# A change to a kernel

A Trainium2 kernel in raw Bass. Each change is traced through the code before it is run; then its result is given, and at the end why.

## The inputs

From the reference program:

~~~python
kernel_name = 'mk_adaln_d2_jaxref_r8_0af8b9'
~~~

The reference program's inputs, by name, type and shape:

~~~text
L0_attn_x: float32 [4, 1024, 128]
L0_attn_qkv_w: float32 [128, 384]
L0_attn_qkv_b: float32 [384]
L0_attn_out_w: float32 [128, 128]
L0_attn_out_b: float32 [128]
L0_attn_proj: float32 [16, 8, 64]
L0_ffn_Wr: float32 [128, 64]
L0_ffn_br: float32 [64]
L0_ffn_Wup: float32 [64, 128, 32]
L0_ffn_bup: float32 [64, 32]
L0_ffn_Wgate: float32 [64, 128, 32]
L0_ffn_bgate: float32 [64, 32]
L0_ffn_Wdown: float32 [64, 32, 128]
L0_ffn_bdown: float32 [64, 128]
L0_c: float32 [4, 128]
L0_wmod: float32 [128, 768]
L1_attn_W_qkv: float32 [384, 128]
L1_attn_W_out: float32 [128, 128]
L1_attn_b_out: float32 [128]
L1_ffn_w_gate: float32 [352, 128]
L1_ffn_w_up: float32 [352, 128]
L1_ffn_w_down: float32 [128, 352]
L1_c: float32 [4, 128]
L1_wmod: float32 [128, 768]
~~~

## The kernel

This version passes the check below. Parts that the changes do not touch are left out, as marked.

~~~python
from contextlib import ExitStack
import concourse.bass as bass
from concourse import mybir
F32 = mybir.dt.float32
F16 = mybir.dt.float16
BF16 = mybir.dt.bfloat16
U32 = mybir.dt.uint32
ALU = mybir.AluOpType
ACT = mybir.ActivationFunctionType
AX = mybir.AxisListType
ds = bass.ds
P = 128
NB = 4
L = 1024
T = NB * L
ST = 512
NC = L // P
WS = 64.0
NH, HD, MF = 16, 8, 64
E, HH = 64, 32
GS, NG = 64, T // 64
BUDGET = NG * 16
EBLK = E * HH // P
FS = 32768.0
LN_EPS = 1e-5
FIRST = 1
# ... lines 27 to 29 left out
class Chain:
    def __init__(self, eng, sem, turn=None, per=0, first=0):
        self.eng, self.sem, self.turn, self.per, self.n, self.first = eng, sem, turn, per, 0, first
    def __call__(self, ins):
        self.n += 1
        ins.then_inc(self.sem, 1)
        base = 0 if self.turn is None else self.turn * self.per
        self.eng.wait_ge(self.sem, base + self.first + self.n)
    def end(self):
# ... lines 39 to 50 left out
    step(nc.vector.tensor_reduce(mx, blocks(src), AX.X, ALU.max, apply_absolute_value=True))
    step(nc.vector.scalar_tensor_tensor(sc, mx, 1.0 / 6.0, w["tiny"][:, 0:n // 16], ALU.mult, ALU.max))
    return nc.vector.reciprocal(rc, sc)
def fp4_divide(nc, src, n, w):
    return nc.vector.scalar_tensor_tensor(blocks(w["xn"][:, 0:n]), blocks(src), 1.0 - 2.0 ** -24,
                                          by_block(w["rc"][:, 0:n // 16]), ALU.mult, ALU.mult)
def fp4_normalise(nc, step, src, n, w):
    step(fp4_scales(nc, step, src, n, w))
    return fp4_divide(nc, src, n, w)
# ... lines 60 to 66 left out
def fp4_scale(nc, step, dst, n, w):
    xn = w["xn"][:, 0:n]
    step(nc.vector.tensor_tensor(xn, xn, w["m"][:, 0:n], ALU.subtract))
    return nc.vector.tensor_tensor(blocks(dst), blocks(xn), by_block(w["sc"][:, 0:n // 16]), ALU.mult)
SCALE_STEPS = 1
def fp4_quant(nc, step, src, dst, n, w):
    step(fp4_normalise(nc, step, src, n, w))
    step(fp4_grid(nc, step, n, w))
    return fp4_scale(nc, step, dst, n, w)
def program(nc, x, qkv_w, qkv_b, out_w, out_b, proj, Wr, br, Wup, bup, Wgate, bgate, Wdown, bdown,
            c0, wmod0, W_qkv1, W_out1, b_out1, w_gate, w_up, w_down, c1, wmod1, out):
    hidden = nc.dram_tensor("hidden", (P, T // ST, EBLK // 2 * 3, ST), F32, kind="Internal").ap()
    x_t = x.rearrange("b (s p) d -> (b s) p d", p=P)
    out_t = out.rearrange("b (s p) d -> (b s) p d", p=P)
    ctx = ExitStack()
    with ctx:
        def sb(name, shape, dt=F32):
            return ctx.enter_context(nc.sbuf_tensor(name, shape, dt))
# ... lines 85 to 92 stand in the diff
                runs = [n for n in nums if n - 1 not in nums]
                for first in runs:
                    last = next(n for n in nums if n >= first and n + 1 not in nums)
                    nc.gpsimd.sem_clear(range(first, last + 1))
                nc.all_engine_barrier()
            def sem(name):
                taken.append(stage.enter_context(nc.semaphore(name)))
                return taken[-1]
            stage.callback(clear)
            return sem, stand
        banks = ctx.enter_context(nc.psum_tensor("bank", [P, 8, ST], F32))
        bank = [banks[:, i, :] for i in range(8)]
        XT = sb("XT", [P, T])
        Hhi, Hlo = sb("Hhi", [P, T], F16), sb("Hlo", [P, T], F16)
# ... lines 107 to 121 left out
        Wrs = [sb(f"Wrs{j}", [P, E], F16) for j in "hl"]
        brb = sb("brb", [P, E])
        RS = sb("RS", [P, T // 2])
        keys = sb("keys", [P, T // 2])
        F2f = sb("F2", [P, T // 2])
        F2 = F2f[:].bitcast(F16)
# ... lines 128 to 138 left out
        with ExitStack() as tmp:
            sem, stand = scoped(tmp)
            def tb(name, shape, dt=F32):
                return tmp.enter_context(nc.sbuf_tensor("prep_" + name, shape, dt))
# ... lines 143 to 155 left out
            s_ = {n: sem("prep_" + n) for n in names}
            s_x = [sem(f"prep_x{i}") for i in range(NU)]
            n_load = {"mods": 0, "load": 0, "wo": 0}
            N_FIRST, N_CONST = 3, 15
            def upto(eng, name, n):
                if n > 0:
                    eng.wait_ge(s_[name], FIRST + n)
            def cols(u):
                return slice(u * ST, (u + 1) * ST)
            stand(dma=[s_[n] for n in n_load] + s_x)
            with nc.allow_non_contiguous_dma("small transposed weights"), nc.Block() as block:
                @block.sync
                def _(sp):
                    def load(which, dst, src):
                        sp.dma_start(dst, src).then_inc(s_[which], 16)
# ... lines 171 to 215 left out
                def _(act):
# ... lines 217 to 220 left out
                    def inverse_root(u):
# ... lines 222 to 226 left out
                        nc.scalar.activation(rs[u % 4][:], rs[u % 4][:], ACT.Exp, scale=-0.5).then_inc(s_["rs"], 1)
                    def h_high(u):
# ... lines 229 to 231 left out
                        nc.scalar.activation(Hhi[:, cols(u)], xn[u][:], ACT.Identity, bias=mod[:, 0, 0, b:b + 1],
                                             scale=mod[:, 0, 1, b:b + 1]).then_inc(s_["hi"], 1)
# ... lines 234 to 236 left out
                    for u in range(NU):
# ... lines 238 to 240 left out
                        if u == 2:
                            act.wait_ge(s_["mods"], 16 + n_load["mods"])
                            nc.scalar.activation(ce[:], cT[:], ACT.Exp, scale=-1.0).then_inc(s_["ce"], 1)
# ... lines 244 to 285 left out
                def _(dve):
                    step = Chain(dve, s_["dve"], first=FIRST)
                    def columns(u):
                        upto(dve, "xt", u + 1)
                        nc.vector.tensor_copy(XT[:, cols(u)], psT[u % 2]).then_inc(s_["xtd"], 1)
# ... lines 291 to 299 left out
                    def h_low(u):
                        upto(dve, "hi", u + 1)
                        upto(dve, "h", u + 1)
                        nc.vector.tensor_tensor(Hlo[:, cols(u)], hf[u % 4][:], Hhi[:, cols(u)],
                                                ALU.subtract).then_inc(s_["lo"], 1)
                    columns(0)
                    upto(dve, "const", N_FIRST)
                    nc.vector.tensor_tensor(centre_w[:], ident[:], mean_w[:], ALU.subtract).then_inc(s_["cw"], 1)
# ... lines 308 to 342 left out
        SORT_LOCAL = []
# ... lines 344 to 352 left out
        def compare_exchange(dst, src, size, flip):
# ... lines 354 to 356 left out
            first, second = a[:, :, 0:m], a[:, :, m:size]
# ... lines 358 to 362 left out
        def sort_local(dve, a, stepped, base, pads, scores_in, first, last):
            held = HELD if a == 2 else None
            own = slice(a * SORTED_RUN, (a + 1) * SORTED_RUN)
            for i in range(first, last):
# ... lines 367 to 370 left out
                src = RS[:, own] if i == 0 else keys[:, own] if i == held else pads[(i + 1) % 2][:]
                dst = keys[:, own] if i + 1 in (len(SORT_LOCAL), held) else pads[i % 2][:]
                compare_exchange(dst, src, *SORT_LOCAL[i]).then_inc(stepped, 1)
        class Router:
            def __init__(self, tag, tmp, sem):
                def tb(name, shape):
                    return tmp.enter_context(nc.sbuf_tensor(f"{tag}_{name}", shape, F32))
# ... lines 378 to 381 left out
                self.s = {n: sem(f"{tag}_{n}") for n in (
# ... lines 383 to 411 left out
            def inverse_root(self, act, ps, u):
# ... lines 413 to 417 left out
                nc.scalar.activation(self.rs[:], self.rs[:], ACT.Exp, scale=-0.5).then_inc(self.s["rs"], 1)
            def h_high(self, act, s, u):
                act.wait_ge(*self.done(u, "xn"))
                nc.scalar.activation(Hhi[:, s * ST:(s + 1) * ST], self.xn[:], ACT.Identity,
                                     bias=mod[:, 0, 3, s // 2:s // 2 + 1],
                                     scale=mod[:, 0, 4, s // 2:s // 2 + 1]).then_inc(self.s["hi"], 1)
# ... lines 424 to 439 left out
            def h_low(self, dve, s, u):
# ... lines 441 to 443 left out
                nc.vector.tensor_tensor(Hlo[:, own], self.hf[:], Hhi[:, own], ALU.subtract).then_inc(self.s["lo"], 1)
            def less_maximum(self, dve, ps, u):
# ... lines 446 to 454 left out
                nc.vector.tensor_tensor(lg[:], lg[:], self.mx[:].unsqueeze(2).to_broadcast([P, 4, E]),
                                        ALU.subtract).then_inc(self.s["lg"], 1)
# ... lines 457 to 467 left out
        def causal_attention():
            NCH, NU = T // P, T // ST
            with ExitStack() as tmp:
                sem, stand = scoped(tmp)
                def tb(name, shape):
                    return tmp.enter_context(nc.sbuf_tensor("att_" + name, shape, F32))
# ... lines 474 to 496 left out
                s_ = {n: sem("att_" + n) for n in names}
                s_load = {n: sem("att_load_" + n) for n in ("w1", "wq", "ew", "wg", "wr")}
                n_load = dict.fromkeys(s_load, 16)
                rt = Router("att_rt", tmp, sem)
# ... lines 501 to 504 left out
                SORTS = {}
                for a, counts in enumerate(([6, 6, 6, 6, 6, 5, 5, 5], [8, 8, 8, 7, 7, 7], [7, 6, 6, 6])):
                    first = 0
# ... lines 508 to 511 left out
                MERGES = {26: (0, 5), 27: (5, 5)}
                stand(dma=list(s_load.values()))
                with nc.allow_non_contiguous_dma("small transposed weights"), nc.Block() as block:
                    @block.sync
                    def _(sp):
                        def load(which, dst, src):
                            sp.dma_start(dst, src).then_inc(s_load[which], 16)
# ... lines 519 to 551 left out
                    def _(pe):
                        def project(s):
                            cols = slice(s * ST, (s + 1) * ST)
# ... lines 555 to 559 left out
                            for i in range(2):
                                split_mm(nc, psX[i], Wqkv[0][:, i * P:(i + 1) * P], Wqkv[1][:, i * P:(i + 1) * P],
                                         Hhi[:, cols], Hlo[:, cols]).then_inc(s_["qk"], 1)
                        def tokens(t):
                            return slice(t % 4 * P, t % 4 * P + P)
                        def features(t):
# ... lines 566 to 568 left out
                            for i in range(4):
                                for r in range(4):
                                    rows, p = slice(32 * r, 32 * r + 32), 2 * r + i % 2
                                    m = nc.tensor.matmul(psF[r][:, i * P:(i + 1) * P], projbd[rows, p * P:(p + 1) * P],
                                                         (q, k)[i // 2][s % 2][rows, tokens(t)], start=True, stop=True,
                                                         tile_position=(32 * r, 0))
                                    if i == 3:
                                        m.then_inc(s_["f"], 1)
                        def keys_by_token(t):
                            s = t // 4
                            pe.wait_ge(*feats_out(t + 1))
                            for r in range(4):
                                rows = slice(32 * r, 32 * r + 32)
                                m = nc.tensor.matmul(psF[r][:, 0:256], k[s % 2][rows, tokens(t)],
                                                     projbd[rows, 256 * r:256 * r + 256], start=True, stop=True,
                                                     tile_position=(32 * r, 0))
# ... lines 585 to 588 left out
                        def scores(t, g):
                            pe.wait_ge(s_["fe"], FIRST + 4 * t + 2 * g + 2)
                            pe.wait_ge(s_["me"], FIRST + 2 * t + g)
                            pe.wait_ge(s_["mo"], FIRST + 2 * t + g)
                            nc.tensor.matmul(psX[1].rearrange("p (a l) -> p a l", l=P), identb[:],
                                             above[:].unsqueeze(1).to_broadcast([P, 4, P]), start=True, stop=True,
                                             skip_group_check=True)
                            for i in range(4):
                                r = 2 * g + i // 2
                                for half in range(2):
                                    rows = slice(64 * half, 64 * half + 64)
                                    m = nc.tensor.matmul(psX[half][:, i * P:(i + 1) * P], qk[t % 2][rows, r, 2 + i % 2, :],
                                                         qk[t % 2][rows, r, i % 2, :], start=half == 0, stop=True,
                                                         skip_group_check=True)
                                    if i == 3:
                                        m.then_inc(s_["Ao" if half else "Ae"], 1)
                        def state(t):
                            pe.wait_ge(*keys_out(t + 1))
                            pe.wait_ge(s_["vd"], FIRST + t // 4 + 1)
                            for h in range(NH):
                                half, p = h % 2, h // 2
                                m = nc.tensor.matmul(psM[64 * half:64 * half + 64, 256 + p * 32:256 + (p + 1) * 32],
                                                     kt[t % 2][:, h * MF:(h + 1) * MF], v_of(t, h), start=p == 0, stop=True,
                                                     skip_group_check=True, tile_position=(0, 64 * half))
                            m.then_inc(s_["S"], 1)
                        def from_state(t):
                            pe.wait_ge(s_["Sv"], states(t))
                            for g in range(2):
                                for r in range(4):
                                    p = 4 * g + r
                                    nc.tensor.matmul(psO[32 * r:32 * r + 32, g * P:(g + 1) * P],
                                                     Ss[(t - 1) % 2][:, p * 32:(p + 1) * 32], qk[t % 2][:, p // 2, p % 2, :],
                                                     start=g == 0, stop=False, skip_group_check=True,
                                                     tile_position=(0, 32 * r))
                        def from_chunk(t, g):
                            pe.wait_ge(s_["me"], FIRST + 2 * t + g + 1)
                            pe.wait_ge(s_["mo"], FIRST + 2 * t + g + 1)
                            for half in range(2):
                                for r in range(4):
                                    m = nc.tensor.matmul(psO[32 * r:32 * r + 32, g * P:(g + 1) * P],
                                                         v_of(t, 8 * g + 2 * r + half), am[:, g, half, r * P:(r + 1) * P],
                                                         start=t % NC == 0 and g == 0 and half == 0, stop=half == 1,
                                                         skip_group_check=True, tile_position=(0, 32 * r))
# ... lines 632 to 734 left out
                    def _(act):
                        def projected(s):
                            if s > 1:
                                act.wait_ge(s_["kt"], FIRST + 2 * (4 * s - 4))
                            for i, dst in enumerate((q, k)):
                                act.wait_ge(s_["qk"], FIRST + 2 * s + i + 1)
                                nc.scalar.activation(dst[s % 2][:], psX[i], ACT.Identity, bias=bqk[:, i:i + 1],
                                                     scale=1.0 / WS).then_inc(s_["qke"], 1)
# ... lines 743 to 759 left out
                        def outputs(t):
# ... lines 761 to 763 left out
                            nc.scalar.copy(ob[:], psO[:, 0:256]).then_inc(s_["Od"], 1)
                        def finished(t):
                            act.wait_ge(s_["Y"], FIRST + t // 4)
                            act.wait_ge(s_["C"], FIRST + t + 1)
                            nc.scalar.copy(cT[:, t % 4 * P:(t % 4 + 1) * P], psM[:, 0:P]).then_inc(s_["cd"], 1)
                        def gated(s):
                            act.wait_ge(s_["Y"], FIRST + s + 1)
                            act.wait_ge(s_["xu"], FIRST + s)
                            nc.scalar.activation(yt[:], psM, ACT.Identity, bias=ga_bo[:, 0, s // 2:s // 2 + 1],
                                                 scale=mod[:, 0, 2, s // 2:s // 2 + 1]).then_inc(s_["yd"], 1)
# ... lines 774 to 809 left out
                    def _(dve):
# ... lines 811 to 847 left out
                        def add_x(s):
                            cols = slice(s * ST, (s + 1) * ST)
                            dve.wait_ge(s_["yd"], FIRST + s + 1)
                            nc.vector.tensor_tensor(XT[:, cols], XT[:, cols], yt[:], ALU.add).then_inc(s_["xu"], 1)
                        def sort(t, part):
                            if t in SORTS:
                                a, first, n = SORTS[t]
# ... lines 855 to 857 left out
                            if t in MERGES:
                                first, n = MERGES[t]
# ... lines 860 to 867 left out
                        def weights(t):
# ... lines 869 to 891 left out
                            if t in (10, 11):
                                half = slice((t - 10) * E * HH // 2, (t - 9) * E * HH // 2)
# ... lines 894 to 926 left out
                                if s == 1:
                                    dve.wait_ge(s_load["wr"], n_load["wr"])
                                if s > 0:
                                    rt.less_maximum(dve, psM, s - 1)
                            if ph == 3 and s > 0:
                                rt.take_scores(dve, psX[0], s - 1, s - 1)
                            weights(t)
                        values(0)
                        for t in range(NCH):
# ... lines 936 to 942 stand in the diff
            rec, y = [ug[:, 12, :], ug[:, 13, :]], ug[:, 14, :]
            hh = spare[4:8]
            sq, rs, xn, hf = spare[0:4]
            psW, psY, psD = bank[0:4], bank[4:6], bank[6]
            psC, psV = bank[7], bank[6]
            s_W, s_hh, s_dn = ([sem(f"ex_{n}{j}") for j in range(4)] for n in ("W", "hh", "dn"))
            s_pg = [[sem(f"ex_pg{i}{part}") for part in "ab"] for i in range(2)]
            s_pp = sem("ex_pp")
            s_D, s_dd, s_rec, s_y, s_x = (sem("ex_" + n) for n in ("D", "dd", "rec", "y", "x"))
            s_cen, s_sq, s_var, s_ln, s_rs, s_xn, s_h, s_hi, s_lo = (
                sem("ex_" + n) for n in ("cen", "sq", "var", "ln", "rs", "xn", "h", "hi", "lo"))
            def upto(eng, s, n):
                if not isinstance(n, int) or n > 0:
                    eng.wait_ge(s, FIRST + n)
            def tiles(eng, tile):
                tile(0, 0, 0, None)
                route_done(eng, 1)
                with eng.Fori(0, NB - 1) as r:
# ... lines 961 to 963 left out
            def on_sp(sp):
                def load(t, j, part):
                    own = parts[part]
                    sp.dma_start(pg[j % 2][:, own, :], hidden[:, ds(t, 1), 6 * j + own.start:6 * j + own.stop, :].rearrange(
                        "p t k c -> p (t k) c")).then_inc(s_pg[j % 2][part], 16)
                def buffer_used(t, j, part):
                    for i in (2 * part, 2 * part + 1):
                        sp.wait_ge(s_hh[i], FIRST + t * 4 + j + 1)
                route_done(sp, load)
                with sp.Fori(0, NT - 1) as t:
                    for j in range(NJ):
                        for part in range(2):
# ... lines 976 to 981 left out
            def on_pool(pool):
                for t in range(NT):
                    for j in range(NJ):
                        for part in range(2):
                            pool.wait_ge(s_pg[j % 2][part], 16 + 16 * (t * 2 + j // 2 + 1))
                            u, g = (pg[j % 2][:, 3 * part + i, :] for i in (1, 2))
                            nc.gpsimd.tensor_tensor(u, u, g, ALU.mult).then_inc(s_pp, 1)
            def on_pe(pe):
# ... lines 990 to 997 left out
                def tile(t, j, b, before):
                    cols = ds(t * ST, ST)
                    if before is None:
                        route_done(pe, 0)
                    for k in range(EBLK + AHEAD):
                        if k < EBLK:
                            upto(pe, s_hh[k % 4], t * 4 + k // 4)
                            nc.tensor.matmul(psW[k % 4][:, :], spread[:, k, :], F2[:, cols], start=True,
                                             stop=True).then_inc(s_W[k % 4], 1)
                        if k == 1:
                            upto(pe, s_dd, t)
                            upto(pe, s_ln, t - 1)
                            nc.tensor.matmul(psD[:, :], ones16[:], F2[:, cols], start=True,
                                             stop=True).then_inc(s_D, 1)
                            upto(pe, s_y, t)
                            for i in range(2):
                                nc.tensor.matmul(psY[j][:, :], bd[i][:], F2[:, cols], start=i == 0,
                                                 stop=False)
                        if k >= AHEAD:
                            n = k - AHEAD
                            upto(pe, s_hh[n % 4], t * 4 + n // 4 + 1)
                            nc.tensor.matmul(psY[j][:, :], Wd[:, n, :], hh[n % 4][:], start=False,
                                             stop=n == EBLK - 1).then_inc(s_dn[n % 4], 1)
                        if before is not None and k == 5:
                            centre(t - 1)
# ... lines 1023 to 1028 stand in the diff
            def on_act(act):
                def normal(t, b):
                    upto(act, s_cen, t + 1)
                    nc.scalar.activation(sq[:], psC[:, :], ACT.Square).then_inc(s_sq, 1)
                    upto(act, s_var, t + 1)
                    nc.scalar.activation(rs[:], psV[:, :], ACT.Ln, bias=eps_ln[:]).then_inc(s_ln, 1)
                    upto(act, s_ln, t + 1)
                    nc.scalar.activation(rs[:], rs[:], ACT.Exp, scale=-0.5).then_inc(s_rs, 1)
                    upto(act, s_xn, t + 1)
                    act.nop(nofuse=True)
                    nc.scalar.activation(Hhi[:, ds(t * ST, ST)], xn[:], ACT.Identity,
                                         bias=mod[:, 1, 0, ds(b, 1)],
                                         scale=mod[:, 1, 1, ds(b, 1)]).then_inc(s_hi, 1)
                def tile(t, j, b, before):
                    if before is not None:
                        normal(t - 1, before)
# ... lines 1045 to 1047 left out
            def on_dve(dve):
# ... lines 1049 to 1056 left out
                def h_low(t):
# ... lines 1058 to 1060 left out
                    nc.vector.tensor_tensor(Hlo[:, own], hf[:], Hhi[:, own], ALU.subtract).then_inc(s_lo, 1)
                def tile(t, j, b, before):
                    cols = ds(t * ST, ST)
                    for k in range(EBLK):
# ... lines 1065 to 1072 left out
                                                ALU.mult).then_inc(s_hh[k % 4], 1)
                        if k == 1:
                            upto(dve, s_D, t + 1)
                            nc.vector.tensor_scalar(rec[0][:], psD[:, :], FS * 1e-6, WS, ALU.add,
                                                    ALU.mult).then_inc(s_dd, 1)
                        if k in (2, 4, 6, 8):
                            part = slice((k // 2 - 1) * P, k // 2 * P)
                            upto(dve, s_dd, t + 1)
                            nc.vector.reciprocal(rec[1][:, part], rec[0][:, part]).then_inc(s_rec, 1)
                        if before is not None and k == 13:
# ... lines 1083 to 1088 stand in the diff
                    upto(dve, s_y, t + 1)
                    nc.vector.scalar_tensor_tensor(XT[:, cols], y[:], mod[:, 0, 5, ds(b, 1)],
                                                   XT[:, cols], ALU.mult, ALU.add).then_inc(s_x, 1)
                tiles(dve, tile)
                normalise(NT - 1, NB - 1)
                h_low(NT - 1)
            return on_sp, on_pe, on_act, on_dve, on_pool, s_pg[0] + s_pg[1]
        def route():
            ITEMS = T // ST * EBLK
            SHIFTS = (27, 23, 19, 15, 11, 7, 3, 0)
# ... lines 1099 to 1102 left out
            NU_, NGT, NM, NOFF = 9, 6, 4, 4
# ... lines 1104 to 1107 left out
            slot = lambda m: m % EBLK // 2 * 3 + m % 2
            W = T // 2
            with ExitStack() as tmp:
                sem, stand = scoped(tmp)
                def tb(name, shape, dt=F32):
                    return tmp.enter_context(nc.sbuf_tensor("so_" + name, shape, dt))
                other = tb("other", [P, W])
# ... lines 1115 to 1119 left out
                key = [keys, tb("key1", [P, W])]
# ... lines 1121 to 1124 left out
                from_v = tb("from_v", [P, W])
                scr = bank[7]
                G, lo, pre, gm, chosen = (scr[:, 32 * i:32 * i + n] for i, n in enumerate((32, 1, 32, 32, 32)))
                cg, cg16, need = tb("cg", [P, 1]), tb("cg16", [P, 1], F16), tb("need", [P, 1])
                ends, nd = tb("ends", [P, 16], F16), tb("nd", [P, 16])
# ... lines 1130 to 1132 left out
                same_e = tb("same_e", [P, P], F16)
                swap = tb("swap", [P, P], F16)
                ug = tb("ug", [P, NU_ + NGT, ST])
                u, g = [ug[:, i, :] for i in range(NU_)], [ug[:, NU_ + i, :] for i in range(NGT)]
                off = [tb(f"off{i}", [P, 2, ST]) for i in range(NOFF)]
                made = [tb(f"made{i}", [P, ST]) for i in range(NM)]
                psU, psG = bank[1:4], bank[4:7]
                s_U, s_G, s_u, s_g, s_made = (sem(f"so_{n}") for n in ("U", "G", "u", "g", "made"))
                s_store = [sem(f"so_store{i}") for i in range(NM)]
                s_off = [sem(f"so_off{i}") for i in range(NOFF)]
                fhi, flo = tb("fhi", [P, W], F16), tb("flo", [P, W], F16)
# ... lines 1144 to 1151 stand in the diff
                pads = [tb(f"pad{i}", [P, SORTED_RUN]) for i in range(2)]
                s_sort, s_held = sem("so_sort"), sem("so_held")
                def gate_taken(eng, m):
                    if m >= BY_DVE or m >= 0 and put_off(m):
# ... lines 1156 to 1171 stand in the diff
                            eng.wait_ge(s_store[i], 16 + 16 * (kept(ITEMS) // NM))
                        for i in range(NOFF):
                            eng.wait_ge(s_off[i], 16 + 16 * (puts(ITEMS) // NOFF))
                        what(0, 0, 0)
                        what(0, 0, 1)
                        what(0, 1, 0)
                        what(0, 1, 1)
                    elif eng is nc.tensor:
# ... lines 1180 to 1191 stand in the diff
                    def _(pool):
                        step = Chain(pool, s_pc, first=FIRST)
                        for m in (below, same_half, first_half, same_e, swap, zero32):
                            step(nc.gpsimd.memset(m[:], 0.0))
                        step(nc.gpsimd.iota(kk[:], pattern=[[1, 16]], base=0, channel_multiplier=0,
                                            allow_small_or_imprecise_dtypes=True))
                        a, z = slice(0, E), slice(E, P)
                        step(nc.gpsimd.memset(first_half[a, z], 1.0))
                        for h, o in ((a, z), (z, a)):
                            step(nc.gpsimd.memset(same_half[h, h], 1.0))
                            step(nc.gpsimd.memset(below[h, h], 1.0))
                            step(nc.gpsimd.affine_select(out=below[h, h], in_=below[h, h], compare_op=ALU.is_gt,
                                                         fill=0.0, base=0, pattern=[[1, E]], channel_multiplier=-1))
                            step(nc.gpsimd.memset(swap[h, o], 1.0))
                            step(nc.gpsimd.affine_select(out=swap[h, o], in_=swap[h, o], compare_op=ALU.is_equal,
                                                         fill=0.0, base=0, pattern=[[-1, E]], channel_multiplier=1))
                            step(nc.gpsimd.memset(same_e[h, :], 1.0))
                            step(nc.gpsimd.affine_select(out=same_e[h, :], in_=same_e[h, :], compare_op=ALU.is_equal,
                                                         fill=0.0, base=0, pattern=[[0, 2], [-1, E]],
# ... lines 1211 to 1223 left out
                    def _(act):
                        rt.square(act, bank[0], 0)
                        rt.inverse_root(act, bank[7], 0)
                        rt.h_high(act, LAST, 0)
                        rt.exponent(act, 0)
                        for m in range(ITEMS):
                            k, n = m % EBLK, m - BY_DVE
# ... lines 1231 to 1240 left out
                            nc.scalar.activation(to_u, psU[m % 3][:, :], ACT.Silu, bias=bu[:, k:k + 1],
                                                 scale=1.0 / WS).then_inc(s_u, 1)
                            if n >= 0 or put_off(m):
                                act.wait_ge(s_G, FIRST + m + 1)
                                act.wait_ge(s_u, FIRST + m + 1)
                                if not put_off(m) and kept(m) - kept(BY_DVE) >= NGT:
                                    act.wait_ge(s_made, FIRST + kept(m) - NGT + 1)
                                nc.scalar.activation(to_g, psG[m % 3][:, :], ACT.Identity,
                                                     bias=bg[:, k:k + 1]).then_inc(s_g, 1)
                            if n == AHEAD + IN_ROUNDS - 1:
# ... lines 1251 to 1263 stand in the diff
                        def store(first, last):
                            for m in range(first, last):
                                tile = hidden[:, m // EBLK, :, :]
                                if put_off(m):
                                    i = puts(m)
                                    sp.wait_ge(s_g, FIRST + copies(m + 1))
                                    sp.dma_start(tile[:, slot(m):slot(m) + 2, :], off[i % NOFF][:]).then_inc(
                                        s_off[i % NOFF], 16)
                                else:
# ... lines 1273 to 1277 left out
                        sp.dma_start(other[0:E, :], key[1][E:P, :]).then_inc(s_sw, 16)
                        sp.dma_start(other[E:P, :], key[1][0:E, :]).then_inc(s_sw, 16)
# ... lines 1280 to 1282 left out
                    def _(pe):
                        rt.centre(pe, bank[0], LAST, 0)
                        rt.variance(pe, bank[7], 0)
                        def up_and_gate(first, last):
                            for m in range(first, last):
                                tile, k = m // EBLK, m % EBLK
                                cols, w = slice(tile * ST, tile * ST + ST), slice(k * P, k * P + P)
                                if m > 2:
                                    pe.wait_ge(s_u, FIRST + m - 2)
                                split_mm(nc, psU[m % 3][:, :], Wu[0][:, w], Wu[1][:, w], Hhi[:, cols],
                                         Hlo[:, cols]).then_inc(s_U, 1)
                                gate_taken(pe, m - 3)
                                split_mm(nc, psG[m % 3][:, :], Wg[0][:, w], Wg[1][:, w], Hhi[:, cols],
                                         Hlo[:, cols]).then_inc(s_G, 1)
# ... lines 1297 to 1314 left out
                        nc.tensor.matmul(bank[0][:, 96:128], same_half[:], eq[:], start=True, stop=True).then_inc(s_pe, 1)
                        up_and_gate(at, at + 1)
                        pe.wait_ge(s_sel, FIRST + 1)
                        nc.tensor.matmul(bank[0][:, 128:160], same_e[:], sel[:], start=True, stop=True).then_inc(s_ne, 1)
                        up_and_gate(at + 1, at + 7)
                        pe.wait_ge(s_cg, FIRST + 1)
                        nc.tensor.matmul(bank[0][:, 160:161], same_e[:], cg16[:], start=True, stop=True).then_inc(s_cgt, 1)
                        up_and_gate(at + 7, at + 9)
                        pe.wait_ge(s_ends, FIRST + 1)
                        nc.tensor.matmul(bank[0][:, 176:192], swap[:], ends[:], start=True, stop=True).then_inc(s_ofs, 1)
# ... lines 1325 to 1327 left out
                    def _(dve):
# ... lines 1329 to 1377 left out
                        nc.vector.drain().then_inc(s_top, 1)
# ... lines 1379 to 1392 left out
                        for r in range(ROUNDS):
# ... lines 1394 to 1399 left out
                            step(nc.vector.scalar_tensor_tensor(ok[:], bank[0][:, 0:16], float(BUDGET), th[:],
# ... lines 1401 to 1406 left out
                        step(nc.vector.tensor_reduce(h01[:], bank[0][:, 0:64], AX.X, ALU.add))
                        step(nc.vector.tensor_tensor_scan(cum[:], bank[0][:, 96:128], zero32[:], 0.0, ALU.add, ALU.add))
                        step(nc.vector.tensor_tensor(cum[:], cum[:], bank[0][:, 96:128], ALU.subtract))
                        step(nc.vector.scalar_tensor_tensor(pre, bank[0][:, 64:96], h01[:], cum[:], ALU.add, ALU.add))
# ... lines 1411 to 1414 left out
                        nc.vector.tensor_reduce(vv[:, 0:1], gm, AX.X, ALU.min).then_inc(s_vh, 1)
                        dve.wait_ge(s_ne, FIRST + 1)
                        step(nc.vector.tensor_reduce(ne[:], bank[0][:, 128:160], AX.X, ALU.add))
                        dve.wait_ge(s_vh, FIRST + 1)
                        dve.wait_ge(s_vo, FIRST + 32)
                        step(nc.vector.tensor_reduce(v[:], vv[:], AX.X, ALU.min))
                        step(nc.vector.tensor_scalar(key[0][:], RS[:], v[:], None, ALU.is_gt, ALU.add, accum_out=cg[:]))
                        nc.vector.tensor_reduce(cg16[:], cg[:], AX.X, ALU.max).then_inc(s_cg, 1)
                        step(nc.vector.tensor_scalar(key[1][:], RS[:], v[:], None, ALU.is_equal))
                        dve.wait_ge(s_cgt, FIRST + 1)
                        step(nc.vector.scalar_tensor_tensor(need[:], ne[:], float(GS), bank[0][:, 160:161], ALU.mult,
                                                            ALU.subtract))
                        step(nc.vector.tensor_tensor_scan(other[:], key[1][:], key[1][:], 0.0, ALU.add, ALU.max))
                        run = other[:].rearrange("p (c t) -> p c t", t=P)
                        nc.vector.tensor_reduce(ends[:], run[:, :, P - 1:P], AX.X, ALU.max).then_inc(s_ends, 1)
                        step(nc.vector.tensor_tensor(key[0][:], other[:], key[1][:], ALU.mult))
                        nc.vector.scalar_tensor_tensor(from_v[:], RS[:], v[:], RS[:], ALU.is_ge, ALU.mult)
                        dve.wait_ge(s_ofs, FIRST + 1)
# ... lines 1433 to 1451 stand in the diff
            EPS = 1e-6
            NT, CH = T // ST, ST // P
            with ExitStack() as tmp:
                sem, stand = scoped(tmp)
                def tb(name, shape):
                    return tmp.enter_context(nc.sbuf_tensor("la_" + name, shape, F32))
                qT = tb("qT", [P, T])
                kt = [tb(f"kt{i}", [P, 2, P]) for i in range(4)]
                vt = [tb(f"vt{i}", [P, 2, P + 1]) for i in range(4)]
# ... lines 1461 to 1464 left out
                names = ("one", "kv", "k", "v", "acc", "q", "qd", "kvd", "kT", "kTd", "M", "Md", "nd", "dn", "rd", "at",
                         "t", "ot", "x", "cen", "sq", "var", "ln", "rs", "xn", "h")
                s_ = {n: sem("la_" + n) for n in names}
                psKV, psQ, psA, psN, psS, psT, psC = bank[0:2], bank[2], bank[3], bank[4], bank[5], bank[6], bank[7]
                def upto(eng, name, n):
                    if n > 0:
                        eng.wait_ge(s_[name], FIRST + n)
# ... lines 1472 to 1475 left out
                with nc.Block() as block:
# ... lines 1477 to 1481 left out
                    def _(pe):
# ... lines 1483 to 1498 left out
                        def queries(t):
                            upto(pe, "ln", max(0, t - t % 2 - 3 + t % 2))
                            upto(pe, "qd", t)
                            cols = slice(t * ST, (t + 1) * ST)
                            split_mm(nc, psQ, W1[0][:, 0:P], W1[1][:, 0:P], Hhi[:, cols], Hlo[:, cols]).then_inc(s_["q"], 1)
# ... lines 1504 to 1511 left out
                        def products(t):
# ... lines 1513 to 1520 left out
                            m.then_inc(s_["nd"], 1)
# ... lines 1522 to 1575 left out
                    def _(act):
# ... lines 1577 to 1581 left out
                        def turned(b):
                            upto(act, "kT", b + 1)
                            upto(act, "M", b - 1)
                            nc.scalar.copy(kvT[b % 2][:, 0:P], psS[:, 0:P]).then_inc(s_["kTd"], 1)
                        def gated(t):
                            upto(act, "t", t + 1)
                            upto(act, "x", t - 1)
                            nc.scalar.activation(ot[t % 2][:], psT, ACT.Identity, bias=ga_bo[:, 1, t // 2:t // 2 + 1],
                                                 scale=mod[:, 1, 2, t // 2:t // 2 + 1]).then_inc(s_["ot"], 1)
# ... lines 1591 to 1594 left out
                        def inverse_root(t):
# ... lines 1596 to 1599 left out
                            nc.scalar.activation(rs[:], rs[:], ACT.Exp, scale=-0.5).then_inc(s_["rs"], 1)
                        def modulated(t):
                            b = t // 2
                            upto(act, "xn", t + 1)
                            nc.scalar.activation(H32[:, t * ST:(t + 1) * ST], xn[:], ACT.Identity,
                                                 bias=mod[:, 1, 3, b:b + 1], scale=mod[:, 1, 4, b:b + 1]).then_inc(s_["h"], 1)
# ... lines 1606 to 1699 left out
        def fp4_network():
            CH = ST // P
            NT = T // ST
            with ExitStack() as tmp:
                sem, stand = scoped(tmp)
                def tb(name, shape, dt=F32):
                    return tmp.enter_context(nc.sbuf_tensor("ff_" + name, shape, dt))
# ... lines 1707 to 1720 left out
                s_hs, s_T1, s_xq, s_T2, s_e2, s_GU, s_sg, s_m, s_T3, s_e3, s_hq, s_Y, s_xo, s_T4, s_e4, s_out, s_dve = (
                    sem("ff_" + n) for n in ("hs", "T1", "xq", "T2", "e2", "GU", "sg", "m", "T3", "e3", "hq", "Y", "xo",
                                             "T4", "e4", "out", "dve"))
                s_xn, s_hn, s_round, s_grid = (sem("ff_" + n) for n in ("xn", "hn", "round", "grid"))
                def upto(eng, s, n):
                    if not isinstance(n, int) or n > 0:
                        eng.wait_ge(s, FIRST + n)
# ... lines 1728 to 1732 left out
                with nc.Block() as block:
# ... lines 1734 to 1805 left out
                    def _(act):
                        def take_h(t):
                            upto(act, s_T1, t)
                            nc.scalar.copy(hs[:], H32[:, t * ST:(t + 1) * ST]).then_inc(s_hs, 1)
                        def take_x(t):
                            upto(act, s_T2, t + 1)
                            upto(act, s_GU, t * CH)
                            nc.scalar.copy(xqT[:], psX[:, :]).then_inc(s_e2, 1)
# ... lines 1814 to 1817 left out
                        def take_hidden(t, k, ps):
# ... lines 1819 to 1821 left out
                            nc.scalar.copy(hqT[0:n, k, :], ps[0:n, :]).then_inc(s_e3, 1)
                        def take_out(t):
                            upto(act, s_T4, t + 1)
                            act.wait_ge(s_out, 16 + t * 16)
                            nc.scalar.copy(ot[:].rearrange("p c d -> p (c d)"), psX[:, :]).then_inc(s_e4, 1)
# ... lines 1827 to 1920 left out
                    def _(pool):
                        for t in range(NT - 1):
                            w, n = work_h[t % 2], CH * I_FF
                            pool.wait_ge(s_round, FIRST + t + 1)
                            nc.gpsimd.tensor_tensor(w["xn"][:], w["xn"][:], w["m"][:], ALU.subtract).then_inc(s_grid, 1)
# ... lines 1926 to 1945 left out
def kernel(**inputs):
# ... lines 1947 to 1952 left out
    for name in _INS:
        a = _np.ascontiguousarray(inputs[name])
        arrays[f"in_{name}_dram"] = a
        args.append(nc.dram_tensor(f"in_{name}_dram", a.shape, _mybir.dt.from_np(a.dtype), kind="ExternalInput").ap())
    for i, (shape, dtype) in enumerate(_OUTS):
        dt = _mybir.dt.from_np(_np.dtype(dtype))
        args.append(nc.dram_tensor(f"out_{i}_dram", shape, dt, kind="ExternalOutput").ap())
# ... lines 1960 to 1962 left out
~~~

## The check

Each version is built for the chip and then run in the instruction-level simulator with its race detector on. The run must end, and the outputs must be finite and agree with the reference within bounds. A version can fail by a data race, a semaphore race, a deadlock, NaN or inf, wrong values, a read of memory that it has not written, or a refusal by the build. The simulator fills memory that was never written with NaN and refuses most reads of bytes that still belong to an earlier tile.

## Change 1, to the kernel above

~~~diff
--- before.py
+++ after.py
@@ -85,8 +85,9 @@
         def scoped(stage):
             taken = []
             def stand(dma=()):
-                for h in taken:
-                    nc.sync.sem_inc(h, 16 if h in dma else FIRST)
+                engines = (nc.sync, nc.scalar, nc.vector, nc.gpsimd, nc.tensor)
+                for i, h in enumerate(taken):
+                    engines[i % len(engines)].sem_inc(h, 16 if h in dma else FIRST)
                 nc.all_engine_barrier()
             def clear():
                 nums = sorted(h.num for h in taken)
@@ -936,7 +937,7 @@
                             chunk(t)
                         divide(NCH - 1)
                         add_x(NU - 1)
-        def experts(sem, ug, spare, route_done):
+        def experts(sem, ug, spare, route_done, beside):
             NT, AHEAD, NJ = T // ST, 2, EBLK // 4
             pg = [ug[:, 6 * i:6 * i + 6, :] for i in range(2)]
             parts = (slice(0, 3), slice(3, 6))
@@ -1023,6 +1024,8 @@
                         if before is not None and k == 8:
                             upto(pe, s_dd, t + 1)
                             variance(t - 1)
+                        if before is None:
+                            beside(pe, k)
                 tiles(pe, tile)
                 centre(NT - 1)
                 variance(NT - 1)
@@ -1083,6 +1086,8 @@
                             normalise(t - 1, before)
                         if before is not None and k == EBLK - 1:
                             h_low(t - 1)
+                        if before is None:
+                            beside(dve, k)
                     upto(dve, s_rec, t * 4 + 4)
                     upto(dve, s_dn[3], t * 4 + 4)
                     nc.vector.tensor_tensor(y[:], psY[j][:, :], rec[1][:], ALU.mult).then_inc(s_y, 1)
@@ -1144,8 +1149,8 @@
                 s_pc, s_dve, s_top = sem("so_pc"), sem("so_dve"), sem("so_top")
                 s_sw, s_cnt, s_tot = sem("so_sw"), sem("so_cnt"), sem("so_tot")
                 s_eq, s_pe, s_sel, s_ne = (sem("so_" + n) for n in ("eq", "pe", "sel", "ne"))
-                s_fl, s_fd, s_vh, s_vo, s_cg, s_cgt, s_ends, s_ofs, s_f = (
-                    sem("so_" + n) for n in ("fl", "fd", "vh", "vo", "cg", "cgt", "ends", "ofs", "f"))
+                s_fl, s_fd, s_vh, s_vo, s_cg, s_cgt, s_ends, s_ofs, s_f, s_le = (
+                    sem("so_" + n) for n in ("fl", "fd", "vh", "vo", "cg", "cgt", "ends", "ofs", "f", "le"))
                 N_MASKS = 22
                 last, LAST = NB - 1, T // ST - 1
                 rt = Router("so_rt", tmp, sem)
@@ -1156,16 +1161,57 @@
                         eng.wait_ge(s_g, FIRST + copies(m + 1))
                     elif m >= 0:
                         eng.wait_ge(s_made, FIRST + kept(m + 1))
-                s_f2 = [sem(f"so_f2{i}") for i in range(2)]
-                def f2_cols(act, half, part):
-                    cols = slice(half * W // 2, (half + 1) * W // 2)
-                    src, s = ((fhi, s_f), (flo, s_fl))[part]
-                    act.wait_ge(s, FIRST + half + 1)
-                    for h in range(2):
-                        dst = F2[E * part:E * part + E, half * T // 2:(half + 1) * T // 2].rearrange(
-                            "p (c a t) -> p c a t", a=2, t=P)
-                        act.dma_start(dst[:, :, h, :], src[E * h:E * h + E, cols].rearrange(
-                            "p (c t) -> p c t", t=P)).then_inc(s_f2[half], 16)
+                PIECES = ((0, ST), (ST, W))
+                s_P, s_F = sem("so_P"), sem("so_F")
+                def choose(dve, i):
+                    first, end = PIECES[i]
+                    chunks = slice(first // P, end // P)
+                    nc.vector.tensor_tensor(other[:, first:end].rearrange("p (c t) -> p c t", t=P),
+                                            key[0][:, first:end].rearrange("p (c t) -> p c t", t=P),
+                                            nd[:, chunks].unsqueeze(2).to_broadcast([P, (end - first) // P, P]),
+                                            ALU.is_le).then_inc(s_le, 1)
+                def scores(dve, i):
+                    cols = slice(*PIECES[i])
+                    dve.wait_ge(s_le, FIRST + i + 1)
+                    nc.vector.tensor_tensor(other[:, cols], other[:, cols], from_v[:, cols], ALU.mult).then_inc(s_fd, 1)
+                def low_parts(dve, i):
+                    cols = slice(*PIECES[i])
+                    dve.wait_ge(s_f, FIRST + i + 1)
+                    nc.vector.scalar_tensor_tensor(flo[:, cols], other[:, cols], FS, fhi[:, cols], ALU.mult,
+                                                   ALU.subtract).then_inc(s_fl, 1)
+                def high_parts(act, i):
+                    cols = slice(*PIECES[i])
+                    act.wait_ge(s_fd, FIRST + i + 1)
+                    nc.scalar.activation(fhi[:, cols], other[:, cols], ACT.Identity, scale=FS).then_inc(s_f, 1)
+                def to_experts(pe, n):
+                    i = 0 if n < 2 else 1
+                    pe.wait_ge(s_f, FIRST + i + 1)
+                    pe.wait_ge(s_fl, FIRST + i + 1)
+                    if n > 1:
+                        pe.wait_ge(s_F, FIRST + n - 1)
+                    for part, src in enumerate((fhi, flo)):
+                        out = slice(E * part, E * part + E)
+                        for h in range(2):
+                            rows = slice(E * h, E * h + E)
+                            m = nc.tensor.matmul(
+                                bank[6 + n % 2][out, :].rearrange("p (c a t) -> p c a t", a=2, t=P)[:, :, h, :],
+                                same_e[rows, out], src[rows, n * ST // 2:(n + 1) * ST // 2].rearrange(
+                                    "p (c t) -> p c t", t=P), start=True, stop=True, skip_group_check=True,
+                                tile_position=(E * h, E * part))
+                    m.then_inc(s_P, 1)
+                def taken(act, n):
+                    act.wait_ge(s_P, FIRST + n + 1)
+                    nc.scalar.copy(F2[:, n * ST:(n + 1) * ST], bank[6 + n % 2]).then_inc(s_F, 1)
+                def beside(eng, k):
+                    if eng is nc.vector:
+                        if k == 1:
+                            choose(eng, 1)
+                        if k == 3:
+                            scores(eng, 1)
+                        if k == 7:
+                            low_parts(eng, 1)
+                    elif k >= EBLK - 4:
+                        to_experts(eng, k - EBLK + 6)
                 def route_done(eng, what):
                     if eng is nc.sync:
                         for i in range(NM):
@@ -1180,12 +1226,14 @@
                         if what == 0:
                             eng.wait_ge(s_u, FIRST + ITEMS)
                             eng.wait_ge(s_g, FIRST + copies(ITEMS))
-                        eng.wait_ge(s_f2[what], FIRST + 64)
+                            to_experts(eng, 0)
+                            to_experts(eng, 1)
+                        eng.wait_ge(s_F, FIRST + (1 if what == 0 else T // ST))
                     elif eng is nc.vector and what == 0:
                         eng.wait_ge(s_made, FIRST + kept(ITEMS))
                 ex_sp, ex_pe, ex_act, ex_dve, ex_pool, s_pg = experts(
                     sem, ug, [t[:] for t in (rt.sq, rt.rs, rt.xn, pads[0], *made)],
-                    route_done)
+                    route_done, beside)
                 stand(dma=s_store + s_off + s_pg)
                 with nc.allow_low_precision("counts up to 2048, exact in float16"), nc.Block() as block:
                     @block.gpsimd
@@ -1251,13 +1299,12 @@
                                 act.wait_ge(s_vh, FIRST + 1)
                                 act.dma_start(vv[0:E, 1:2], vv[E:P, 0:1]).then_inc(s_vo, 16)
                                 act.dma_start(vv[E:P, 1:2], vv[0:E, 0:1]).then_inc(s_vo, 16)
-                        for i in range(2):
-                            cols = slice(i * W // 2, (i + 1) * W // 2)
-                            act.wait_ge(s_fd, FIRST + i + 1)
-                            nc.scalar.activation(fhi[:, cols], other[:, cols], ACT.Identity, scale=FS).then_inc(s_f, 1)
-                            f2_cols(act, i, 0)
-                        for i in range(2):
-                            f2_cols(act, i, 1)
+                        high_parts(act, 0)
+                        for n in range(2):
+                            taken(act, n)
+                        high_parts(act, 1)
+                        for n in range(2, T // ST):
+                            taken(act, n)
                         ex_act(act)
                     @block.sync
                     def _(sp):
@@ -1433,19 +1480,10 @@
                         nc.vector.tensor_scalar(nd[E:P, :], bank[0][E:P, 176:192], -1.0, need[E:P, :], ALU.mult, ALU.add)
                         nc.vector.tensor_scalar(nd[0:E, 1:16], bank[0][0:E, 176:191], -1.0, need[0:E, :], ALU.mult, ALU.add)
                         step(nc.vector.tensor_scalar(nd[0:E, 0:1], need[0:E, :], 1.0, None, ALU.mult))
-                        number = key[0][:].rearrange("p (c t) -> p c t", t=P)
                         step(nc.vector.tensor_scalar(nd[:], nd[:], 0.0, None, ALU.max))
-                        for half in range(2):
-                            cols, chunks = slice(half * W // 2, (half + 1) * W // 2), slice(8 * half, 8 * half + 8)
-                            step(nc.vector.tensor_tensor(run[:, chunks, :], number[:, chunks, :],
-                                                         nd[:, chunks].unsqueeze(2).to_broadcast([P, 8, P]), ALU.is_le))
-                            step(nc.vector.tensor_tensor(other[:, cols], other[:, cols], from_v[:, cols], ALU.mult))
-                            nc.vector.drain().then_inc(s_fd, 1)
-                        for half in range(2):
-                            cols = slice(half * W // 2, (half + 1) * W // 2)
-                            dve.wait_ge(s_f, FIRST + half + 1)
-                            nc.vector.scalar_tensor_tensor(flo[:, cols], other[:, cols], FS, fhi[:, cols], ALU.mult,
-                                                           ALU.subtract).then_inc(s_fl, 1)
+                        choose(dve, 0)
+                        scores(dve, 0)
+                        low_parts(dve, 0)
                         route_done(dve, 0)
                         ex_dve(dve)
         def linear_attention(H32):
~~~

### Trace

1. The diff, hunk by hunk.
 - `stand`: the starting `sem_inc` of each semaphore now rotates over five engines.
 - `experts` takes `beside`. It is called on PE and DVE at every `k` of tile 0 only.
 - Semaphores: `s_le`, `s_P`, `s_F` are new; the two `s_f2` go.
 - `f2_cols` (DMA into `F2`) is replaced by `choose`, `scores`, `low_parts`, `high_parts`, `to_experts`, `taken`. They touch `other`, `key[0]`, `from_v`, `nd`, `fhi`, `flo`, `F2`, `same_e` and banks 6 and 7.
 - `route_done` on PE calls `to_experts` 0 and 1, then waits on `s_F`.
 - The ACT tail and the DVE tail use the new helpers.

2. `stand`. Could an increment race with a stage's wait? Each engine issues its `sem_inc` and then joins `nc.all_engine_barrier()`, still the last line of `stand`. Every later wait or DMA increment follows that barrier. The previous stage's `clear` also ends in a barrier. Values stay 16 for `dma` handles and 1 otherwise. This closes.

3. Space and names. No SBUF or PSUM tensor is added, and semaphores grow by one net. The new `taken` lives in `route`; the list of that name is local to `scoped`. `run` is still defined for `ends`. No clash is printed.

4. Column mapping. T = 4096, W = 2048, `PIECES` = (0,512),(512,2048). Piece 0 uses `nd[:, 0:4]` and piece 1 `nd[:, 4:16]`, matching 4 and 12 chunks of 128. Tile n reads source columns 256n to 256n+255. Tiles 0 and 1 end at 512, inside piece 0; tile 2 starts at 512 and tile 7 ends at 2048. Output index `(c a t)` places source row half h, chunk c at column 256c+128h, as the old DMA did.

5. Do the matmuls copy exactly? `same_e[h, :]` is filled with 1 and then kept where p equals the column modulo 64, so `same_e[rows, out]` is a 64×64 identity. Operands are float16, with K = 64 and M = 64. Each output is one float16 value plus zeros in fp32, and ACT writes it back as float16. The high part lands in partitions 0-63 and the low part in 64-127, as before. Values hold.

6. DVE chain. `choose(dve, 0)` follows a stepped `nd` write. `from_v` has no increment of its own, but later instructions on the same in-order queue were stepped before it is read. `scores(0)` waits `s_le` ≥ 2 and gives `s_fd` = 2. ACT makes `fhi` and gives `s_f` = 2; `low_parts(0)` waits for it and gives `s_fl` = 2. Piece 1 runs at k = 1, 3 and 7 with waits `s_le` ≥ 3 and `s_f` ≥ 3. `other[:, 512:2048]` is not read by ACT until `s_fd` = 3. Expert scratch is in `ug`, `made`, `pads[0]` and router tiles, so `other`, `key[0]` and `from_v` survive.

7. First use of banks 6 and 7. Bank 7 held `scr` (`pre`, `gm`, `chosen`), all DVE work before `low_parts(0)`; `to_experts` waits `s_fl` ≥ 2, which is later on DVE. Bank 6 was `psG[2]`. PE waits `s_g` for all copies, and the last items go through ACT, so `gate_taken` waits on `s_g` for `m >= BY_DVE`. Earlier readers were awaited at each bank reuse. This closes.

8. Does `psD` collide with bank 6? At k = 1 PE writes `psD`, after `s_F` ≥ 2, so `taken(0)` has finished. At k = 12 `to_experts(2)` overwrites bank 6. DVE reads `psD` at its k = 1 and waits `s_dd` at k = 2 before later `hh` work. PE at k = 12 has waited for `s_hh[2]` of block 10, so the read is complete. The old value is free.

9. PE loop. EBLK = 16 and AHEAD = 2, so k runs 0 to 17. k = 12 gives n = 2 and k = 17 gives n = 7: six calls. n = 2 waits `s_F` ≥ 2, n = 3 ≥ 3, n = 7 ≥ 7, the last meaning `taken(5)` has released bank 7. `route_done(pe, 1)` waits `s_F` ≥ 9, which `taken(7)` gives. Later `psC` and `psD` writes follow that.

10. Is there a wait cycle? PE at k = 12 needs `s_fl` = 3, from DVE k = 7. DVE there needs `s_W` and `s_dn` blocks that PE has issued and the `s_pg` and `s_pp` counts, plus ACT's `high_parts(1)`. That needs `taken(1)`, whose `s_P` = 3 PE gave before tile 0. ACT then takes 2 to 7 as PE produces them. Printed tile 0 ACT work begins with `if before is not None`, so nothing there is awaited. No cycle.

11. PE against PE. The calls for h = 0 and h = 1 use `tile_position=(0, …)` and `(64, …)` and write disjoint columns of the same bank and partitions, with no wait between. Is that ordered? The Trainium skill's PSUM page says that two TensorE writes from different row tiles of one tiling mode into one bank × quadrant raise a collision on the chip. Its TensorE page says matmuls start and end in program order, though row tiles overlap. So this is a real hazard on silicon. The check is a simulator run: the values at disjoint columns do not depend on the overlap, both writes sit on one queue, and `start=True` on each leaves no accumulation to lose. Whether the detector treats row tiles as concurrent is not shown. This stays open as a possible B.

12. Operand legality. Row start 64 and column start 64 match the operands' start partitions. The output of 256 strided fp32 columns stays in one bank, and ACT reads 512 fp32 of PSUM into SBUF. GpSimd is not involved. Legal.

13. Weighing. Counts, banks, mapping and waits close. The riskiest new access is the `to_experts` write into bank 6 at k = 12, closed by `upto(pe, s_hh[n % 4], ...)` following DVE's wait on `s_dd`. The one open danger is the pair of row tiles in one bank, which would surface as a PSUM conflict if the detector models it. The forecast is a pass, with B as the main alternative.

Verdict before the run: it passes the check (chance of passing: 66 in 100).

### Result

The version failed with a data race.

~~~text
PsumBankConflict: PSUM bank conflict (core 0): PE WRITE(bank) and the earlier PE WRITE(bank) both use PSUM bank 6, partitions 0-31, and nothing orders them: the earlier instruction is PE instruction #3633 and engine PE is only synchronized with PE instructions through #3632. PSUM collision: two Tensor Engine matmuls from different row tiles (stationary operands at SBUF partitions 0 and 64, tiling mode 64x64) write the same PSUM bank quadrant (partitions 0-63 and 0-63) without ordering. The PE array runs different row tiles of one tiling mode concurrently; on trn2 this is NRT error 1004 (PSUM_COLLISION) at 4 or more fp32 columns per matmul and silently wrong sums at 1-2 columns.
Prior Instruction I-9015 :  PE Matmult wait:S[so_fl]>=2 out=[dt.float32@bank_set+3072:[[4096, 64], [256, 2], [1, 128]]] in=[dt.float16@so_fhi_set:[[2048, 64], [1, 256]], dt.float16@so_same_e_set:[[128, 64], [1, 64]]] start_tensor_calc=True stop_tensor_calc=True tile_size=(64, 64) tile_position=(0, 0) 
Current Instruction I-9016 :  PE Matmult out=[dt.float32@bank_set+3200:[[4096, 64], [256, 2], [1, 128]]] in=[dt.float16@so_fhi_set+131072:[[2048, 64], [1, 256]], dt.float16@so_same_e_set+8192:[[128, 64], [1, 64]]] start_tensor_calc=True stop_tensor_calc=True tile_size=(64, 64) tile_position=(64, 0) 
~~~

## Trying a fix

Step 11 found it: I-9015 and I-9016, `to_experts(pe, 0)` with h = 0 and 1, are row tiles 0 and 64 writing bank 6. Both need one row tile; `swap[:, o]` selects either source half with K = 128, so no semaphore is needed.

~~~diff
--- before.py
+++ after.py
@@ -1193,10 +1193,10 @@
                         out = slice(E * part, E * part + E)
                         for h in range(2):
-                            rows = slice(E * h, E * h + E)
+                            pick = slice(E * (1 - h), E * (1 - h) + E)
                             m = nc.tensor.matmul(
                                 bank[6 + n % 2][out, :].rearrange("p (c a t) -> p c a t", a=2, t=P)[:, :, h, :],
-                                same_e[rows, out], src[rows, n * ST // 2:(n + 1) * ST // 2].rearrange(
+                                swap[:, pick], src[:, n * ST // 2:(n + 1) * ST // 2].rearrange(
                                     "p (c t) -> p c t", t=P), start=True, stop=True, skip_group_check=True,
-                                tile_position=(E * h, E * part))
+                                tile_position=(0, E * part))
                     m.then_inc(s_P, 1)
                 def taken(act, n):
~~~

Columns 64-127 of `swap` hold an identity in rows 0-63 and zeros below; columns 0-63 hold the reverse. Each product therefore copies one half exactly, provided the finite other half meets zeros. All four matmuls now span every row, and only the column tile differs, as in `state(t)`. No count or space changes. The remaining risks are a left-out line that overwrites `swap` and a later fault of change 1 hidden by the first message; both look small. Chance of passing: 85 in 100.

The patched version passed the check.

The run confirms that one row tile per bank clears the reported collision; the patched version was not run on a chip. The patch cures the fault and adds no wait. "Both need one row tile" is too strong: a semaphore wait between the two writes, or separate banks, would also do.

## Why change 1 failed

The deciding rule is in the message and on the Trainium skill's PSUM page: two TensorE writes from different row tiles of one tiling mode may not share a bank × quadrant unordered, and disjoint columns do not help. Before the change these lines had no matmul: `f2_cols` filled `F2` by DMA.

A chip would be harmed: each matmul writes 256 columns, and the page measured error 1004 from 4 columns up.

The trace in hindsight. Step 11 found the very pair, cited the rule and called it "a real hazard on silicon", then set it aside because "the values at disjoint columns do not depend on the overlap, both writes sit on one queue". Neither reason answers the rule, which goes by bank × quadrant and names TensorE against TensorE. The check runs with a race detector on, so leaving the detector's reach open and still forecasting a pass was a misweighing. Step 13 repeated it by ranking the bank 6 reuse at k = 12 as the riskiest access.

The kept code shows the discipline: `features` sends row tile `32 * r` to its own `psF[r]`, and `scores` sends each `half` to `psX[half]`. The lines that give `psF` and `psX` their banks are left out.

Steps 4 and 9 hold on a recount, and the patched version keeps the mapping and the calls that they count.

To carry over. When a change adds matmuls that read different partition groups as their contraction rows, list the bank and quadrant each writes. Two row tiles of one tiling mode into one bank × quadrant with nothing ordering them is a collision even at disjoint columns and on one queue.
